# A change to a kernel

A Trainium2 kernel in Tile for eight cores. Each change is traced through the code before it is run; then its result is given, and at the end why.

## The inputs

From the reference program:

~~~python
kernel_name = 'mk_prb_d1_jaxref_r8_639fe7'
~~~

The reference program's inputs, by name, type and shape, before any split over the cores:

~~~text
L0_attn_x: bfloat16 [32, 256, 128]
L0_attn_W_el: bfloat16 [128, 24]
L0_attn_b_el: bfloat16 [24]
L0_attn_W_le: bfloat16 [24, 128]
L0_attn_b_le: bfloat16 [128]
L0_ffn_router_w: bfloat16 [8, 128]
L0_ffn_w1: bfloat16 [8, 512, 128]
L0_ffn_b1: bfloat16 [8, 512]
L0_ffn_w2: bfloat16 [8, 128, 512]
L0_ffn_b2: bfloat16 [8, 128]
~~~

## The kernel

This version passes the check below.

~~~python
import numpy as np
import ml_dtypes
import concourse.bass as bass
from concourse import mybir
from concourse.libnrt import (
    TRN2_NUM_CORES_PER_NODE,
    PhysicalAddress,
    get_dma_mask_from_physical,
    logical_to_physical_core_id,
)
F32 = mybir.dt.float32
BF16 = mybir.dt.bfloat16
ALU = mybir.AluOpType
ACTF = mybir.ActivationFunctionType
AX = mybir.AxisListType
ENG = mybir.EngineType
P = 128
NC = 8
E = 8
J = 8
CHUNKS = [(0, 4), (4, 2), (6, 2)]
LAG = 5
AHEAD = 4
U = 3
C = 128
NODE = TRN2_NUM_CORES_PER_NODE
_A = np.array([[1, 1, 1, 0, 1, 1, 1, 0, 0, 0, 1, 1], [1, 1, 0, 1, 1, 1, 0, 0, 0, 1, 1, 0], [1, 0, 1, 1, 1, 0, 0, 0, 1, 1, 0, 1], [0, 1, 1, 1, 0, 0, 0, 1, 1, 0, 1, 1], [0, 0, 0, 0, 1, 1, 1, 1, 1, 1, 1, 1], [1, 1, 1, 1, 0, 0, 0, 0, 0, 0, 0, 0], [0, 0, 0, 0, 1, 1, 1, 1, 0, 0, 0, 0], [1, 1, 0, 0, 1, 1, 0, 0, 1, 1, 0, 0], [1, 0, 1, 0, 1, 0, 1, 0, 1, 0, 1, 0], [0, 1, 0, 1, 0, 1, 0, 1, 0, 1, 0, 1], [1, 0, 0, 1, 1, 0, 0, 1, 1, 0, 0, 1], [0, 1, 1, 0, 0, 1, 1, 0, 0, 1, 1, 0]], dtype=np.float32)
def input_shard_spec():
    return {}
def _const_f32():
    out = np.zeros((128, 117), np.float64)
    ka = np.abs(np.fft.fftfreq(128)).astype(np.float32).astype(np.float64) + 1e-8
    out[:, 0] = -0.5 * ka
    out[:, 1] = -0.1 * ka * ka
    out[:, 2] = np.pi - ka
    out[:, 3] = np.pi / 2 + ka
    lx = np.log(np.array([2.0, 4.0, 8.0, 16.0, 32.0]))
    n = 5.0
    den = n * np.sum(lx * lx) - np.sum(lx) ** 2
    out[:, 4:9] = -(n * lx - np.sum(lx)) / den
    out[:, 9:17] = np.arange(8)
    for g in range(4):
        out[g:96:4, 17 + g] = 1.0
    for j in range(8):
        out[j:64:8, 21 + j] = 1.0
    flat = np.arange(8)[None, :] * 128 + np.arange(128)[:, None]
    for i, size in enumerate((4, 16, 64, 256, 1024)):
        out[:, 29 + 8 * i : 37 + 8 * i] = (flat < size) / size
        out[:, 69 + 8 * i : 77 + 8 * i] = flat < size
    out[:8, 109:117] = np.eye(8)
    return out.astype(np.float32)
def _const_cas():
    k = np.arange(128)
    ang = 2 * np.pi * np.outer(k, k) / 128
    cas = np.cos(ang) + np.sin(ang)
    return np.concatenate([cas, cas - cas[:, 0:1]], axis=1).astype(np.float32)
def _const_bf16():
    out = np.zeros((128, 3, 128), np.float32)
    out[:, 0, :] = np.eye(128)
    H = np.concatenate([_A.T, np.eye(12, dtype=np.float32)], axis=1)
    for g in range(4):
        for jj in range(12):
            for i in range(24):
                out[i * 4 + g, 1, jj * 4 + g] = H[jj, i]
            for i in range(12):
                out[jj * 4 + g, 2, i * 4 + g] = 1.0
    return out.astype(ml_dtypes.bfloat16)
def kernel(tc, ins, outs):
    nc = tc.nc
    ins = {k: v[tuple(slice(None) for _ in v.shape)] for k, v in ins.items()}
    x = ins["L0_attn_x"]
    w_el, b_el = ins["L0_attn_W_el"], ins["L0_attn_b_el"]
    w_le, b_le = ins["L0_attn_W_le"], ins["L0_attn_b_le"]
    rw, w1, b1 = ins["L0_ffn_router_w"], ins["L0_ffn_w1"], ins["L0_ffn_b1"]
    w2, b2 = ins["L0_ffn_w2"], ins["L0_ffn_b2"]
    out = outs[0][:, :, :]
    cf_d = nc.inline_tensor(_const_f32(), "ecc_cf")
    cs_d = nc.inline_tensor(_const_cas(), "ecc_cas")
    cb_d = nc.inline_tensor(_const_bf16(), "ecc_cb")
    v = nc.vector
    a = nc.scalar
    import contextlib
    with contextlib.ExitStack() as st:
        const = st.enter_context(tc.tile_pool(name="const", bufs=1))
        work = st.enter_context(tc.tile_pool(name="work", bufs=1))
        hpool = st.enter_context(tc.tile_pool(name="hpool", bufs=12))
        xpool = st.enter_context(tc.tile_pool(name="xpool", bufs=4))
        dram = st.enter_context(tc.tile_pool(name="dram", bufs=1, space=bass.MemoryType.DRAM))
        ph = st.enter_context(tc.tile_pool(name="ph", bufs=4, space=bass.MemoryType.PSUM))
        py = st.enter_context(tc.tile_pool(name="py", bufs=2, space=bass.MemoryType.PSUM))
        pm = st.enter_context(tc.tile_pool(name="pm", bufs=2, space=bass.MemoryType.PSUM))
        st.enter_context(tc.manual_schedule(engines={ENG.PE, ENG.DVE, ENG.Activation, ENG.Pool, ENG.SP}))
        def misc(shape, dt):
            return pm.tile(shape, dt, tag="m", name="m")
        xh = work.tile([8, C], BF16, name="xh")
        cf = const.tile([P, 117], F32, name="cf")
        cas = const.tile([P, 256], F32, name="cas")
        cb = const.tile([P, 3, P], BF16, name="cb")
        W1n = work.tile([P, E, 4, C], BF16, name="w1n")
        W2n = work.tile([P, E, 512], BF16, name="w2n")
        W1p = [work.tile([P, 4, C], BF16, name=f"w1p{e}") for e in range(E)]
        w1v = w1.rearrange("e (p k) c -> p e k c", k=4)
        w2v = w2.rearrange("e c f -> c e f")
        b1b = const.tile([P, E, 4], BF16, name="b1b")
        rwT = const.tile([P, E], BF16, name="rwT")
        wel = const.tile([P, 24], BF16, name="wel")
        bel = const.tile([1, 24], BF16, name="bel")
        ble = const.tile([1, C], BF16, name="ble")
        wle = const.tile([P, C], BF16, name="wle")
        b2r = const.tile([64, C], BF16, name="b2r")
        x_core = x.flatten_outer_dims().rearrange("(r t) c -> r t c", r=NC)
        xa = work.tile([P, 4, C], BF16, name="xa")
        xb = work.tile([P, 2, 2, C], BF16, name="xb")
        xs = [xa[:], xb[:, 0], xb[:, 1]]
        xtile = lambda j: xa[:, j, :] if j < 4 else xb[:, (j - 4) // 2, j % 2, :]
        with nc.allow_non_contiguous_dma(reason="small strided loads"):
            a.dma_start(out=cb[:], in_=cb_d[:, :, :])
            a.dma_start(out=W1n[:, 0], in_=w1v[:, 0])
            pid = nc.sync.partition_id()
            nc.sync.dma_start(
                out=xa[:], in_=x_core[bass.ds(pid, 1), 0:512, :].rearrange("r (p j) c -> (r p) j c", j=4)
            )
            nc.sync.dma_start(
                out=xb[:], in_=x_core[bass.ds(pid, 1), 512:1024, :].rearrange("r (h p j) c -> p (r h) j c", h=2, j=2)
            )
            a.dma_start(out=W2n[:, 0], in_=w2v[:, 0])
            a.dma_start(out=b1b[:], in_=b1.rearrange("e (p k) -> p e k", k=4))
            nc.sync.dma_start(out=rwT[:], in_=rw.rearrange("e c -> c e"))
            nc.sync.dma_start(out=cf[:], in_=cf_d[:, :])
            for e0, e1 in ((1, 2), (2, 4), (4, 6), (6, 8)):
                nc.sync.dma_start(out=W1n[:, e0:e1], in_=w1v[:, e0:e1])
                nc.sync.dma_start(out=W2n[:, e0:e1], in_=w2v[:, e0:e1])
            nc.sync.dma_start(out=cas[:], in_=cs_d[:, :])
            nc.gpsimd.dma_start(out=xh[:], in_=x[0, 0:8, :])
            nc.gpsimd.dma_start(out=wel[:], in_=w_el[:, :])
            nc.gpsimd.dma_start(out=bel[:], in_=b_el.unsqueeze(0))
            nc.gpsimd.dma_start(out=ble[:], in_=b_le.unsqueeze(0))
            nc.gpsimd.memset(wle[:], 0.0)
            nc.gpsimd.dma_start(out=wle[0:96, :], in_=w_le.unsqueeze(1).broadcast_to([24, 4, C]))
            nc.gpsimd.dma_start(out=b2r[:], in_=b2.unsqueeze(1).broadcast_to([E, 8, C]))
        ident = cb[:, 0, :]
        ones_f = const.tile([P, P], F32, name="ones_f")
        ones_b = const.tile([P, P], BF16, name="ones_b")
        epsT = const.tile([P, 1], F32, name="epsT")
        XN = work.tile([P, J, C], BF16, name="XN")
        v.memset(ones_b[:], 1.0)
        v.memset(epsT[:], 1e-5)
        v.memset(XN[:, :, 0:1], 1.0)
        v.memset(ones_f[:], 1.0)
        a.preload_act_table_set("natural_log_exp_and_others")
        warm = ph.tile([P, 512], F32, name="h", tag="h")
        for i in range(24):
            nc.tensor.matmul(warm[:, 0:128], lhsT=ones_b[:], rhs=ones_b[:], start=True, stop=True)
        load = {"s": 0.0, "v": 0.0}
        done = set()
        def pick(cs, cv, first=None):
            k = first if first and "G" not in done else "s" if load["s"] + cs <= load["v"] + cv else "v"
            load[k] += cs if k == "s" else cv
            return k
        def copy(dst, src, k):
            if k == "s":
                a.copy(dst, src)
            else:
                v.tensor_copy(dst, src)
        W1T, W2T = {}, {}
        def shift_w(e, eng):
            eng.tensor_tensor(out=W1p[e][:, :, 1:C], in0=W1n[:, e, :, 1:C],
                              in1=W1n[:, e, :, 0:1].broadcast_to([P, 4, C - 1]), op=ALU.subtract)
            eng.tensor_copy(W1p[e][:, :, 0:1], b1b[:, e, :].unsqueeze(2))
        def transposes(t, o, src):
            for k in range(4):
                nc.tensor.transpose(t[:, o + k, :], src(k), ident)
        def prep_w(e):
            t = misc([P, 8, P], BF16)
            transposes(t, 4, lambda k: W2n[:, e, :].rearrange("c (p k) -> c k p", k=4)[:, k, :])
            transposes(t, 0, lambda k: W1p[e][:, k, :])
            wt = work.tile([P, 8, P], BF16, name=f"wt{e}")
            copy(wt[:], t[:], pick(0.9, 0.6, "v"))
            W1T[e], W2T[e] = wt[:, 0:4, :], wt[:, 4:8, :]
        mv = work.tile([P, J, 2], F32, name="mv")
        rstd = work.tile([P, J], F32, name="rstd")
        xnTh = [work.tile([P, 512], BF16, name=f"xnT{h}") for h in range(2)]
        xTh = [work.tile([P, 512], BF16, name=f"xT{h}") for h in range(2)]
        xnT = [xnTh[0][:], xnTh[1][:, 0:256], xnTh[1][:, 256:512]]
        st6 = work.tile([P, J + 1, 6], F32, name="st6")
        mvh = work.tile([8, 2], F32, name="mvh")
        rh = work.tile([8, 1], F32, name="rh")
        s8 = work.tile([8, C], F32, name="s8")
        def raw_transpose(h):
            t = misc([P, 4, P], BF16)
            transposes(t, 0, lambda k: xtile(4 * h + k))
            return t
        def stats(js):
            for j in js:
                v.bn_stats(st6[:, j, :], xtile(j))
            for j in js:
                v.bn_aggr(mv[:, j, :], st6[:, j, :])
        def rs(dst, var, eps):
            a.activation(dst, var, ACTF.Ln, bias=eps, scale=1.0)
            a.activation(dst, dst, ACTF.Exp, scale=-0.5)
        def normalize(j):
            v.tensor_scalar(out=XN[:, j, 1:C], in0=xtile(j)[:, 1:C], scalar1=mv[:, j, 0:1],
                            scalar2=rstd[:, j : j + 1], op0=ALU.subtract, op1=ALU.mult)
        B = [P, J, E]
        rt = misc([P, 72], F32)
        flat = lambda t: t[:].rearrange("p j t -> p (j t)")
        tr = ph.tile([P, 4, P], BF16, name="h", tag="h")
        transposes(tr, 0, lambda k: xtile(k))
        a.copy(xTh[0][:], flat(tr))
        shift_w(0, v)
        stats(range(4))
        tw = ph.tile([P, 8, P], BF16, name="h", tag="h")
        wt0 = work.tile([P, 8, P], BF16, name="wt0")
        W1T[0], W2T[0] = wt0[:, 0:4, :], wt0[:, 4:8, :]
        transposes(tw, 4, lambda k: W2n[:, 0, :].rearrange("c (p k) -> c k p", k=4)[:, k, :])
        transposes(tw, 0, lambda k: W1p[0][:, k, :])
        rs(rstd[:, 0:4], mv[:, 0:4, 1], epsT[:])
        a.copy(wt0[:], tw[:])
        v.bn_stats(st6[0:8, J, :], xh[:])
        v.bn_stats(st6[:, 4, :], xtile(4))
        v.bn_aggr(mvh[:], st6[0:8, J, :])
        v.bn_aggr(mv[:, 4, :], st6[:, 4, :])
        tr1 = ph.tile([P, 4, P], BF16, name="h", tag="h")
        transposes(tr1, 0, lambda k: xtile(4 + k))
        for e in range(1, E):
            shift_w(e, nc.gpsimd)
        tn = misc([P, 4, P], BF16)
        warm = ph.tile([P, 512], F32, name="h", tag="h")
        nc.tensor.matmul(rt[:, 64:72], lhsT=ones_b[:], rhs=rwT[:], start=True, stop=True)
        for j in range(4):
            nc.tensor.matmul(rt[:, 8 * j : 8 * j + 8], lhsT=xTh[0][:, j * P : j * P + P], rhs=rwT[:], start=True, stop=True)
        for i in range(8):
            nc.tensor.matmul(warm[:, 0:128], lhsT=ones_b[:], rhs=ones_b[:], start=True, stop=True)
        for j in range(4):
            normalize(j)
            nc.tensor.transpose(tn[:, j, :], XN[:, j, :], ident)
        a.copy(xnTh[0][:], flat(tn))
        v.tensor_copy(xTh[1][:], flat(tr1))
        for j in range(4):
            nc.tensor.matmul(rt[:, 32 + 8 * j : 40 + 8 * j], lhsT=xTh[1][:, j * P : j * P + P], rhs=rwT[:], start=True, stop=True)
        stats((5, 6, 7))
        rs(rstd[:, 4:8], mv[:, 4:8, 1], epsT[:])
        rs(rh[:], mvh[:, 1:2], epsT[0:8, :])
        acc = work.tile([P, J, C], F32, name="acc")
        ob = [work.tile([P, n, C], BF16, name=f"ob{c}") for c, (_, n) in enumerate(CHUNKS)]
        G = work.tile(B, F32, name="G")
        GT = work.tile([64, P], BF16, name="GT")
        gd = dram.tile([E, J * P], BF16, name="gd")
        gBh = [work.tile([P, E - U, 512], BF16, name=f"gB{h}") for h in range(2)]
        gB = [gBh[0][:], gBh[1][:, :, 0:256], gBh[1][:, :, 256:512]]
        Cm = work.tile([P, P], BF16, name="Cm")
        CWg = work.tile([P, 4, P], BF16, name="CWg")
        welf = const.tile([P, 24], F32, name="welf")
        corr = work.tile([P, 256], BF16, name="corr")
        wlg = const.tile([P, 4, C], BF16, name="wlg")
        b2g = const.tile([64, J, C], BF16, name="b2g")
        nc.gpsimd.memset(CWg[:], 0.0)
        nc.gpsimd.tensor_copy(welf[:], wel[:])
        nc.gpsimd.tensor_tensor(out=wlg[:], in0=wle[:].unsqueeze(1).broadcast_to([P, 4, C]),
                                in1=cf[:, 17:21].unsqueeze(2).broadcast_to([P, 4, C]), op=ALU.mult)
        nc.gpsimd.tensor_tensor(out=b2g[:], in0=b2r[:].unsqueeze(1).broadcast_to([64, J, C]),
                                in1=cf[0:64, 21:29].unsqueeze(2).broadcast_to([64, J, C]), op=ALU.mult)
        def second_half():
            t = misc([P, 4, P], BF16)
            for j in range(4, 8):
                normalize(j)
                nc.tensor.transpose(t[:, j - 4, :], XN[:, j, :], ident)
                yield 0.23
            v.tensor_copy(xnTh[1][:], t[:].rearrange("p j t -> p (j t)"))
            done.add("xn1")
            yield 0.33
        def router():
            L = work.tile(B, F32, name="L")
            S = work.tile([P, J], F32, name="S")
            T1 = work.tile(B, F32, name="T1")
            OH = work.tile(B, F32, name="OH")
            EX = work.tile(B, F32, name="EX")
            Z = work.tile([P, J], F32, name="Z")
            M8 = work.tile(B, F32, name="M8")
            IX = work.tile(B, mybir.dt.uint16, name="IX")
            bj = lambda t: t.unsqueeze(1).broadcast_to(B)
            be = lambda t: t.unsqueeze(2).broadcast_to(B)
            v.tensor_tensor(out=T1[:], in0=bj(rt[:, 64:72]), in1=be(mv[:, :, 0]), op=ALU.mult)
            yield 0.26
            v.tensor_tensor(out=L[:], in0=rt[:, 0:64].rearrange("p (j e) -> p j e", e=E), in1=T1[:], op=ALU.subtract)
            yield 0.26
            for j in range(J):
                v.max(M8[:, j, :], L[:, j, :])
            yield 0.6
            v.tensor_tensor(out=T1[:], in0=L[:], in1=be(M8[:, :, 0]), op=ALU.subtract)
            for j in range(J):
                v.max_index(IX[:, j, :], M8[:, j, :], L[:, j, :])
                if j == 3:
                    v.tensor_tensor(out=T1[:], in0=T1[:], in1=be(rstd[:]), op=ALU.mult)
            a.activation(EX[:], T1[:], ACTF.Exp)
            yield 1.2
            v.tensor_tensor(out=OH[:], in0=bj(cf[:, 9:17]), in1=be(IX[:, :, 0]), op=ALU.is_equal)
            v.tensor_tensor(out=L[:], in0=bj(cf[:, 9:17]), in1=be(IX[:, :, 1]), op=ALU.is_equal)
            v.tensor_reduce(out=Z[:], in_=EX[:], axis=AX.X, op=ALU.add)
            v.tensor_tensor(out=OH[:], in0=OH[:], in1=L[:], op=ALU.add)
            yield 0.6
            v.tensor_tensor(out=EX[:], in0=EX[:], in1=OH[:], op=ALU.mult)
            yield 0.26
            v.tensor_reduce(out=S[:], in_=EX[:], axis=AX.X, op=ALU.add)
            yield 0.26
            v.scalar_tensor_tensor(out=S[:], in0=Z[:], scalar=1e-9, in1=S[:], op0=ALU.mult, op1=ALU.add)
            yield 0.2
            v.reciprocal(S[:], S[:])
            yield 0.25
            v.tensor_tensor(out=G[:], in0=EX[:], in1=be(S[:]), op=ALU.mult)
            gb = work.tile([P, E, J], BF16, name="gb")
            v.tensor_copy(gb[:], G[:].rearrange("p j e -> p e j"))
            done.add("G")
            yield 0.5
            yield 0.3
            t2 = misc([64, P], BF16)
            nc.tensor.transpose(t2[:], gb[:].rearrange("p e j -> p (e j)"), ident)
            v.tensor_copy(GT[:], t2[:])
            nc.sync.dma_start(out=gd[:].rearrange("e (j p) -> (e j) p", j=J), in_=GT[:])
            for e0, e1 in ((U, U + 1), (U + 1, E)):
                for h in range(2):
                    nc.sync.dma_start(out=gBh[h][:, e0 - U : e1 - U, :],
                                      in_=gd[e0:e1, h * 512 : h * 512 + 512].unsqueeze(0).broadcast_to([P, e1 - e0, 512]))
            yield 0.3
        def fractal():
            D5 = [P, 5, 8]
            b5 = lambda t: t.unsqueeze(1).broadcast_to(D5)
            sT = work.tile([P, 8], F32, name="sT")
            pr = work.tile(D5, F32, name="pr")
            mean = work.tile([P, 5], F32, name="mean")
            ly = work.tile([P, 5], F32, name="ly")
            D = work.tile([P, 1], F32, name="D")
            wd = work.tile([P, 1], F32, name="wd")
            ar = work.tile([P, 2], F32, name="ar")
            v.tensor_scalar(out=s8[:], in0=xh[:], scalar1=mvh[:, 0:1], scalar2=rh[:], op0=ALU.subtract, op1=ALU.mult)
            yield 0.5
            t = misc([P, 512], F32)
            nc.tensor.matmul(t[:, 0:8], lhsT=s8[:], rhs=cf[0:8, 109:117], start=True, stop=True)
            v.tensor_copy(sT[:], t[:, 0:8])
            yield 0.26
            v.tensor_tensor(out=pr[:], in0=b5(sT[:]), in1=cf[:, 29:69].rearrange("p (i r) -> p i r", r=8), op=ALU.mult)
            yield 0.5
            nc.tensor.matmul(t[:, 64:104], lhsT=ones_f[:], rhs=pr[:].rearrange("p i r -> p (i r)"), start=True, stop=True)
            yield 0.2
            v.tensor_reduce(out=mean[:], in_=t[:, 64:104].rearrange("p (i r) -> p i r", r=8), axis=AX.X, op=ALU.add)
            yield 0.26
            v.tensor_tensor(out=pr[:], in0=b5(sT[:]), in1=mean[:].unsqueeze(2).broadcast_to(D5), op=ALU.is_gt)
            yield 0.26
            v.tensor_tensor(out=pr[:], in0=pr[:], in1=cf[:, 69:109].rearrange("p (i r) -> p i r", r=8), op=ALU.mult)
            yield 0.5
            nc.tensor.matmul(t[:, 128:168], lhsT=ones_f[:], rhs=pr[:].rearrange("p i r -> p (i r)"), start=True, stop=True)
            yield 0.2
            v.tensor_reduce(out=ly[:], in_=t[:, 128:168].rearrange("p (i r) -> p i r", r=8), axis=AX.X, op=ALU.add)
            yield 0.2
            v.tensor_scalar_max(ly[:], ly[:], 1.0)
            yield 0.2
            a.activation(ly[:], ly[:], ACTF.Ln)
            yield 0.5
            v.tensor_tensor(out=ly[:], in0=ly[:], in1=cf[:, 4:9], op=ALU.mult)
            yield 0.2
            v.tensor_reduce(out=D[:], in_=ly[:], axis=AX.X, op=ALU.add)
            yield 0.2
            v.tensor_scalar(out=D[:], in0=D[:], scalar1=1.0, scalar2=2.0, op0=ALU.max, op1=ALU.min)
            yield 0.2
            v.tensor_scalar(out=wd[:], in0=D[:], scalar1=0.2, scalar2=1.0, op0=ALU.mult, op1=ALU.add)
            v.scalar_tensor_tensor(out=ar[:], in0=cf[:, 0:2], scalar=D[:], in1=cf[:, 2:4], op0=ALU.mult, op1=ALU.add)
            yield 0.26
            v.tensor_tensor(out=wd[:], in0=wd[:], in1=D[:], op=ALU.mult)
            yield 0.2
            v.tensor_scalar(out=ar[:], in0=ar[:], scalar1=wd[:], scalar2=None, op0=ALU.subtract)
            yield 0.2
            a.activation(ar[:], ar[:], ACTF.Sin)
            load["s"] += 1.3
            nc.tensor.matmul(t[:, 256:280], lhsT=cas[:, 0:128], rhs=welf[:], start=True, stop=True)
            yield 1.5
            f = work.tile([P, 1], F32, name="f")
            v.tensor_tensor(out=f[:], in0=ar[:, 0:1], in1=ar[:, 1:2], op=ALU.mult)
            yield 0.2
            vv = work.tile([P, 24], F32, name="vv")
            v.tensor_scalar(out=vv[:], in0=t[:, 256:280], scalar1=f[:], scalar2=1.0 / 128, op0=ALU.mult, op1=ALU.mult)
            cs = work.tile([P, P], F32, name="cs")
            v.tensor_scalar(out=cs[:], in0=cas[:, 0:128], scalar1=f[:], scalar2=1.0 / 128, op0=ALU.mult, op1=ALU.mult)
            yield 0.6
            t4 = misc([P, 160], F32)
            nc.tensor.matmul(t4[:, 128:152], lhsT=cas[:, 128:256], rhs=vv[:], start=True, stop=False)
            nc.tensor.matmul(t4[:, 128:152], lhsT=ident[0:1, :], rhs=bel[:], start=False, stop=True)
            nc.tensor.matmul(t4[:, 0:128], lhsT=cas[:, 128:256], rhs=cs[:], start=True, stop=False)
            nc.tensor.matmul(t4[:, 0:128], lhsT=ident[0:1, :], rhs=ble[:], start=False, stop=True)
            yield 0.4
            for g in range(4):
                v.tensor_copy(CWg[:, g, g:96:4], t4[:, 128:152])
            v.tensor_copy(Cm[:], t4[:, 0:128])
            yield 0.6
        def golay():
            t = misc([P, 512], F32)
            parts = [xnTh[g // 2][:, (g % 2) * 256 : (g % 2) * 256 + 256] for g in range(4)]
            for g in range(4):
                nc.tensor.matmul(t[:, 0:256], lhsT=CWg[:, g, :], rhs=parts[g], start=(g == 0), stop=(g == 3))
            yield 0.8
            bits = work.tile([P, 256], BF16, name="bits")
            v.tensor_scalar(out=bits[:], in0=t[:, 0:256], scalar1=0.0, scalar2=None, op0=ALU.is_gt)
            yield 0.6
            nc.tensor.matmul(t[:, 256:512], lhsT=cb[:, 1, :], rhs=bits[:], start=True, stop=True)
            yield 0.5
            syn = work.tile([P, 256], BF16, name="syn")
            v.tensor_scalar(out=syn[:], in0=t[:, 256:512], scalar1=0.5, scalar2=None, op0=ALU.is_gt)
            yield 0.6
            t3 = misc([P, 256], F32)
            nc.tensor.matmul(t3[:], lhsT=cb[:, 2, :], rhs=syn[:], start=True, stop=True)
            yield 0.5
            fix = work.tile([P, 256], BF16, name="fix")
            v.scalar_tensor_tensor(out=fix[:], in0=t3[:], scalar=3.5, in1=syn[:], op0=ALU.is_le, op1=ALU.mult)
            yield 0.4
            v.tensor_tensor(out=corr[:], in0=bits[:], in1=fix[:], op=ALU.not_equal)
            yield 0.3
        yacc, opened = {}, set()
        def acc_mm(c, q, lhsT, rhs, last=False):
            nc.tensor.matmul(yacc[c][:, q, :], lhsT=lhsT, rhs=rhs, start=c not in opened, stop=last, skip_group_check=True)
            opened.add(c)
        def base(c):
            j0, n = CHUNKS[c]
            for q in range(n):
                j = j0 + q
                acc_mm(c, q, xnT[c][:, q * P : q * P + P], Cm[:])
                acc_mm(c, q, corr[:, (j % 2) * P : (j % 2) * P + P], wlg[:, j // 2, :])
                acc_mm(c, q, GT[:], b2g[:, j, :])
        def gated(e, c):
            if e < U:
                return xnT[c]
            w = CHUNKS[c][1] * P
            xg = xpool.tile([P, 512], BF16, name="xg", tag="xg")
            v.tensor_tensor(out=xg[:, 0:w], in0=xnT[c], in1=gB[c][:, e - U, :], op=ALU.mult)
            load["v"] += 0.34 * w / 512
            return xg
        def ffn1(e, c, u, xin):
            w = CHUNKS[c][1] * P
            pk = 512 // w
            t = ph.tile([P, 512], F32, name="h", tag="h")
            for i in range(pk):
                nc.tensor.matmul(t[:, i * w : i * w + w], lhsT=W1T[e][:, u * pk + i, :], rhs=xin[:, 0:w], start=True, stop=True)
            hs = hpool.tile([P, 512], BF16, name="hs", tag="hs")
            if pick(0.48, 0.6, "s") == "s":
                a.activation(hs[:], t[:], ACTF.Relu)
            else:
                v.tensor_scalar_max(hs[:], t[:], 0.0)
            return hs
        def ffn2(e, c, q, hs, y, last):
            w = CHUNKS[c][1] * P
            pk = 512 // w
            for k in range(4):
                o = (k % pk) * w + q * P
                lhsT, rhs = hs[k // pk][:, o : o + P], W2T[e][:, k, :]
                if y is None:
                    acc_mm(c, q, lhsT, rhs, last and k == 3)
                else:
                    nc.tensor.matmul(y[:, q, :], lhsT=lhsT, rhs=rhs, start=(k == 0), stop=(k == 3))
        def gate(e, c, y):
            while "G" not in done:
                next(bg)
            j0, n = CHUNKS[c]
            for q in range(n):
                j = j0 + q
                in1 = xs[c][:, q, :] if e == 0 else acc[:, j, :]
                v.scalar_tensor_tensor(out=acc[:, j, :], in0=y[:, q, :], scalar=G[:, j, e : e + 1], in1=in1,
                                       op0=ALU.mult, op1=ALU.add)
                load["v"] += 0.26
        def finish_chunk(c):
            j0, n = CHUNKS[c]
            v.tensor_tensor(out=ob[c][:], in0=yacc[c][:], in1=acc[:, j0 : j0 + n, :], op=ALU.add)
        def background():
            yield from router()
            yield from second_half()
            yield from fractal()
            yield from golay()
        bg = background()
        credit = 0.0
        def pump(t):
            nonlocal credit
            credit += t
            while credit > 0:
                d = next(bg, None)
                if d is None:
                    credit = 0.0
                    return
                credit -= d
                load["v"] += 0.6 * d
        blocks = [(e, c) for c in (0, 1) for e in range(U)] + [(e, c) for e in range(U, E) for c in (0, 1)]
        blocks += [(e, 2) for e in range(E)]
        units = [(e, c, u) for e, c in blocks for u in range(CHUNKS[c][1])]
        start = {b: units.index((*b, 0)) for b in blocks}
        prep_at = {0: 1, 4: 2, 12: 3}
        for e in range(U, E - 1):
            prep_at[start[e, 0]] = e + 1
        xin, hs, y = {}, {}, {}
        for s in range(len(units) + LAG):
            if s + AHEAD < len(units):
                e, c, u = units[s + AHEAD]
                if u == 0 or s == 0:
                    xin[e, c] = gated(e, c)
            if s in prep_at:
                prep_w(prep_at[s])
            if s < len(units):
                e, c, u = units[s]
                while c and "xn1" not in done:
                    next(bg)
                if (e, c) not in xin:
                    xin[e, c] = gated(e, c)
                hs[e, c, u] = ffn1(e, c, u, xin[e, c])
            if s >= LAG:
                e, c, q = units[s - LAG]
                n = CHUNKS[c][1]
                if q == 0:
                    if e < U:
                        y[c] = py.tile([P, n, C], F32, name="y", tag="y")
                    elif e == U:
                        yacc[c] = py.tile([P, n, C], F32, name="y", tag="y")
                        y[c] = None
                        if c == 2:
                            base(2)
                    if c < 2 and e == E - 1:
                        base(c)
                ffn2(e, c, q, [hs[e, c, u] for u in range(n)], y[c], e == E - 1)
                if q == n - 1:
                    if y[c] is not None:
                        gate(e, c, y[c])
                    if e == E - 1:
                        finish_chunk(c)
            pump(0.5)
        out_core = out.flatten_outer_dims().rearrange("(r t) c -> r t c", r=NC)
        rx = [work.tile([P, NC - 1, n, C], BF16, name=f"rx{c}") for c, (_, n) in enumerate(CHUNKS)]
        with tc.collective(replica_groups=[list(range(NC))], shared_outs=[t[:] for t in rx], sems=len(CHUNKS)) as cc:
            for c, (j0, n) in enumerate(CHUNKS):
                dst = out_core[:, j0 * P : (j0 + n) * P, :].rearrange("r (p j) c -> p r j c", j=n)
                for arm in tc.SwitchCoreId([ENG.Pool, ENG.SP], n=4 * NODE):
                    lg = arm.logical
                    rank = lg % NC
                    chip0 = lg - rank
                    phys = [logical_to_physical_core_id(chip0 % NODE + r, arm.node_id_4 & 1, trn_type="TRN2") for r in range(NC)]
                    if rank != 0:
                        pa = PhysicalAddress.from_phys(phys[0])
                        mask = get_dma_mask_from_physical(phys[rank], phys[0])
                        cc.remote_dma(rx[c][:, rank - 1, :, :], ob[c][:], remote_sem=cc.sems[c],
                                      pid=pa.pnc, routing_id=pa.rid, dma_engine_mask=mask)
                    else:
                        if c == 0:
                            cc.wait_entry_barrier(synchronizes=[])
                        m = sum(bin(get_dma_mask_from_physical(phys[r], phys[0])).count("1") for r in range(1, NC))
                        nc.sync.dma_start(out=dst[:, 0], in_=ob[c][:])
                        cc.wait_inc(cc.sems[c], m, acquire=[rx[c][:]])
                        nc.sync.dma_start(out=dst[:, 1:NC], in_=rx[c][:])
~~~

## The check

Each version is built for the chip and then run in the instruction-level simulator with its race detector on. The run must end, and the outputs must be finite and agree with the reference within bounds. A version can fail by a data race, a semaphore race, a deadlock, NaN or inf, wrong values, a read of memory that it has not written, or a refusal by the build. The simulator fills memory that was never written with NaN and refuses most reads of bytes that still belong to an earlier tile. Tile gives a tile its slot at its first write; tiles of one tag take their slots in the order in which the code first writes them, while other ready work may be reordered; a deadlock over slots is found when the kernel is built.

## Change 1, to the kernel above

~~~diff
--- before.py
+++ after.py
@@ -151,11 +151,14 @@
         warm = ph.tile([P, 512], F32, name="h", tag="h")
         for i in range(24):
             nc.tensor.matmul(warm[:, 0:128], lhsT=ones_b[:], rhs=ones_b[:], start=True, stop=True)
-        load = {"s": 0.0, "v": 0.0}
+        load = {"s": 0.0, "v": 1.0}
         done = set()
         def pick(cs, cv, first=None):
             k = first if first and "G" not in done else "s" if load["s"] + cs <= load["v"] + cv else "v"
-            load[k] += cs if k == "s" else cv
+            if k == "s":
+                load["s"] += cs
+            else:
+                busy(cv)
             return k
         def copy(dst, src, k):
             if k == "s":
@@ -264,64 +267,74 @@
             t = misc([P, 4, P], BF16)
             for j in range(4, 8):
                 normalize(j)
-                nc.tensor.transpose(t[:, j - 4, :], XN[:, j, :], ident)
-                yield 0.23
+                yield 0.23, 0
+            yield 0, 2
+            transposes(t, 0, lambda k: XN[:, 4 + k, :])
+            yield 0, 1
             v.tensor_copy(xnTh[1][:], t[:].rearrange("p j t -> p (j t)"))
             done.add("xn1")
-            yield 0.33
+            yield 0.33, 0
         def router():
             L = work.tile(B, F32, name="L")
             S = work.tile([P, J], F32, name="S")
             T1 = work.tile(B, F32, name="T1")
             OH = work.tile(B, F32, name="OH")
             EX = work.tile(B, F32, name="EX")
+            EX2 = work.tile(B, F32, name="EX2")
             Z = work.tile([P, J], F32, name="Z")
             M8 = work.tile(B, F32, name="M8")
             IX = work.tile(B, mybir.dt.uint16, name="IX")
             bj = lambda t: t.unsqueeze(1).broadcast_to(B)
             be = lambda t: t.unsqueeze(2).broadcast_to(B)
             v.tensor_tensor(out=T1[:], in0=bj(rt[:, 64:72]), in1=be(mv[:, :, 0]), op=ALU.mult)
-            yield 0.26
+            yield 0.14, 0
             v.tensor_tensor(out=L[:], in0=rt[:, 0:64].rearrange("p (j e) -> p j e", e=E), in1=T1[:], op=ALU.subtract)
-            yield 0.26
+            yield 0.14, 0
             for j in range(J):
                 v.max(M8[:, j, :], L[:, j, :])
-            yield 0.6
+                if j % 2:
+                    yield 0.15, 0
             v.tensor_tensor(out=T1[:], in0=L[:], in1=be(M8[:, :, 0]), op=ALU.subtract)
+            yield 0.14, 0
             for j in range(J):
                 v.max_index(IX[:, j, :], M8[:, j, :], L[:, j, :])
-                if j == 3:
+                if j == 1:
                     v.tensor_tensor(out=T1[:], in0=T1[:], in1=be(rstd[:]), op=ALU.mult)
+                if j % 2:
+                    yield 0.2, 0
             a.activation(EX[:], T1[:], ACTF.Exp)
-            yield 1.2
             v.tensor_tensor(out=OH[:], in0=bj(cf[:, 9:17]), in1=be(IX[:, :, 0]), op=ALU.is_equal)
+            yield 0.14, 0
             v.tensor_tensor(out=L[:], in0=bj(cf[:, 9:17]), in1=be(IX[:, :, 1]), op=ALU.is_equal)
+            yield 0.14, 0
+            v.tensor_tensor(out=OH[:], in0=OH[:], in1=L[:], op=ALU.add)
+            yield 0.14, 1
+            v.tensor_tensor(out=EX2[:], in0=EX[:], in1=OH[:], op=ALU.mult)
+            yield 0.14, 0
             v.tensor_reduce(out=Z[:], in_=EX[:], axis=AX.X, op=ALU.add)
-            v.tensor_tensor(out=OH[:], in0=OH[:], in1=L[:], op=ALU.add)
-            yield 0.6
-            v.tensor_tensor(out=EX[:], in0=EX[:], in1=OH[:], op=ALU.mult)
-            yield 0.26
-            v.tensor_reduce(out=S[:], in_=EX[:], axis=AX.X, op=ALU.add)
-            yield 0.26
+            yield 0.14, 0
+            v.tensor_reduce(out=S[:], in_=EX2[:], axis=AX.X, op=ALU.add)
+            yield 0.14, 0
             v.scalar_tensor_tensor(out=S[:], in0=Z[:], scalar=1e-9, in1=S[:], op0=ALU.mult, op1=ALU.add)
-            yield 0.2
+            yield 0.1, 0
             v.reciprocal(S[:], S[:])
-            yield 0.25
-            v.tensor_tensor(out=G[:], in0=EX[:], in1=be(S[:]), op=ALU.mult)
+            yield 0.12, 0
             gb = work.tile([P, E, J], BF16, name="gb")
-            v.tensor_copy(gb[:], G[:].rearrange("p j e -> p e j"))
+            v.tensor_tensor(out=gb[:].rearrange("p e j -> p j e"), in0=EX2[:], in1=be(S[:]), op=ALU.mult)
+            yield 0.14, 0
+            v.tensor_tensor(out=G[:], in0=EX2[:], in1=be(S[:]), op=ALU.mult)
             done.add("G")
-            yield 0.5
-            yield 0.3
+            yield 0.14, 1
             t2 = misc([64, P], BF16)
             nc.tensor.transpose(t2[:], gb[:].rearrange("p e j -> p (e j)"), ident)
+            yield 0, 1
             v.tensor_copy(GT[:], t2[:])
             nc.sync.dma_start(out=gd[:].rearrange("e (j p) -> (e j) p", j=J), in_=GT[:])
             for e0, e1 in ((U, U + 1), (U + 1, E)):
                 for h in range(2):
                     nc.sync.dma_start(out=gBh[h][:, e0 - U : e1 - U, :],
                                       in_=gd[e0:e1, h * 512 : h * 512 + 512].unsqueeze(0).broadcast_to([P, e1 - e0, 512]))
-            yield 0.3
+            yield 0.13, 0
         def fractal():
             D5 = [P, 5, 8]
             b5 = lambda t: t.unsqueeze(1).broadcast_to(D5)
@@ -332,87 +345,117 @@
             D = work.tile([P, 1], F32, name="D")
             wd = work.tile([P, 1], F32, name="wd")
             ar = work.tile([P, 2], F32, name="ar")
+            yield 0, 10
             v.tensor_scalar(out=s8[:], in0=xh[:], scalar1=mvh[:, 0:1], scalar2=rh[:], op0=ALU.subtract, op1=ALU.mult)
-            yield 0.5
+            yield 0.26, 2
             t = misc([P, 512], F32)
             nc.tensor.matmul(t[:, 0:8], lhsT=s8[:], rhs=cf[0:8, 109:117], start=True, stop=True)
+            yield 0, 1
             v.tensor_copy(sT[:], t[:, 0:8])
-            yield 0.26
+            yield 0.07, 0
             v.tensor_tensor(out=pr[:], in0=b5(sT[:]), in1=cf[:, 29:69].rearrange("p (i r) -> p i r", r=8), op=ALU.mult)
-            yield 0.5
+            yield 0.11, 2
             nc.tensor.matmul(t[:, 64:104], lhsT=ones_f[:], rhs=pr[:].rearrange("p i r -> p (i r)"), start=True, stop=True)
-            yield 0.2
+            yield 0, 1
             v.tensor_reduce(out=mean[:], in_=t[:, 64:104].rearrange("p (i r) -> p i r", r=8), axis=AX.X, op=ALU.add)
-            yield 0.26
+            yield 0.11, 0
             v.tensor_tensor(out=pr[:], in0=b5(sT[:]), in1=mean[:].unsqueeze(2).broadcast_to(D5), op=ALU.is_gt)
-            yield 0.26
+            yield 0.11, 0
             v.tensor_tensor(out=pr[:], in0=pr[:], in1=cf[:, 69:109].rearrange("p (i r) -> p i r", r=8), op=ALU.mult)
-            yield 0.5
+            yield 0.11, 2
             nc.tensor.matmul(t[:, 128:168], lhsT=ones_f[:], rhs=pr[:].rearrange("p i r -> p (i r)"), start=True, stop=True)
-            yield 0.2
+            yield 0, 1
             v.tensor_reduce(out=ly[:], in_=t[:, 128:168].rearrange("p (i r) -> p i r", r=8), axis=AX.X, op=ALU.add)
-            yield 0.2
+            yield 0.11, 0
             v.tensor_scalar_max(ly[:], ly[:], 1.0)
-            yield 0.2
+            yield 0.07, 2
             a.activation(ly[:], ly[:], ACTF.Ln)
-            yield 0.5
+            yield 0, 2
             v.tensor_tensor(out=ly[:], in0=ly[:], in1=cf[:, 4:9], op=ALU.mult)
-            yield 0.2
+            yield 0.07, 0
             v.tensor_reduce(out=D[:], in_=ly[:], axis=AX.X, op=ALU.add)
-            yield 0.2
+            yield 0.07, 0
             v.tensor_scalar(out=D[:], in0=D[:], scalar1=1.0, scalar2=2.0, op0=ALU.max, op1=ALU.min)
-            yield 0.2
+            yield 0.07, 0
             v.tensor_scalar(out=wd[:], in0=D[:], scalar1=0.2, scalar2=1.0, op0=ALU.mult, op1=ALU.add)
             v.scalar_tensor_tensor(out=ar[:], in0=cf[:, 0:2], scalar=D[:], in1=cf[:, 2:4], op0=ALU.mult, op1=ALU.add)
-            yield 0.26
+            yield 0.2, 0
             v.tensor_tensor(out=wd[:], in0=wd[:], in1=D[:], op=ALU.mult)
-            yield 0.2
+            yield 0.07, 0
             v.tensor_scalar(out=ar[:], in0=ar[:], scalar1=wd[:], scalar2=None, op0=ALU.subtract)
-            yield 0.2
+            yield 0.13, 2
             a.activation(ar[:], ar[:], ACTF.Sin)
-            load["s"] += 1.3
+            load["s"] += 1.5
             nc.tensor.matmul(t[:, 256:280], lhsT=cas[:, 0:128], rhs=welf[:], start=True, stop=True)
-            yield 1.5
+            yield 0, 4
             f = work.tile([P, 1], F32, name="f")
             v.tensor_tensor(out=f[:], in0=ar[:, 0:1], in1=ar[:, 1:2], op=ALU.mult)
-            yield 0.2
+            yield 0.07, 0
             vv = work.tile([P, 24], F32, name="vv")
             v.tensor_scalar(out=vv[:], in0=t[:, 256:280], scalar1=f[:], scalar2=1.0 / 128, op0=ALU.mult, op1=ALU.mult)
+            yield 0.15, 0
             cs = work.tile([P, P], F32, name="cs")
             v.tensor_scalar(out=cs[:], in0=cas[:, 0:128], scalar1=f[:], scalar2=1.0 / 128, op0=ALU.mult, op1=ALU.mult)
-            yield 0.6
+            yield 0.26, 2
             t4 = misc([P, 160], F32)
             nc.tensor.matmul(t4[:, 128:152], lhsT=cas[:, 128:256], rhs=vv[:], start=True, stop=False)
             nc.tensor.matmul(t4[:, 128:152], lhsT=ident[0:1, :], rhs=bel[:], start=False, stop=True)
             nc.tensor.matmul(t4[:, 0:128], lhsT=cas[:, 128:256], rhs=cs[:], start=True, stop=False)
             nc.tensor.matmul(t4[:, 0:128], lhsT=ident[0:1, :], rhs=ble[:], start=False, stop=True)
-            yield 0.4
+            yield 0, 2
             for g in range(4):
                 v.tensor_copy(CWg[:, g, g:96:4], t4[:, 128:152])
+            yield 0.35, 0
             v.tensor_copy(Cm[:], t4[:, 0:128])
-            yield 0.6
-        def golay():
+            yield 0.2, 2
             t = misc([P, 512], F32)
             parts = [xnTh[g // 2][:, (g % 2) * 256 : (g % 2) * 256 + 256] for g in range(4)]
             for g in range(4):
                 nc.tensor.matmul(t[:, 0:256], lhsT=CWg[:, g, :], rhs=parts[g], start=(g == 0), stop=(g == 3))
-            yield 0.8
+            yield 0, 2
             bits = work.tile([P, 256], BF16, name="bits")
             v.tensor_scalar(out=bits[:], in0=t[:, 0:256], scalar1=0.0, scalar2=None, op0=ALU.is_gt)
-            yield 0.6
+            yield 0.33, 2
             nc.tensor.matmul(t[:, 256:512], lhsT=cb[:, 1, :], rhs=bits[:], start=True, stop=True)
-            yield 0.5
+            yield 0, 2
             syn = work.tile([P, 256], BF16, name="syn")
             v.tensor_scalar(out=syn[:], in0=t[:, 256:512], scalar1=0.5, scalar2=None, op0=ALU.is_gt)
-            yield 0.6
+            yield 0.33, 2
             t3 = misc([P, 256], F32)
             nc.tensor.matmul(t3[:], lhsT=cb[:, 2, :], rhs=syn[:], start=True, stop=True)
-            yield 0.5
+            yield 0, 2
             fix = work.tile([P, 256], BF16, name="fix")
             v.scalar_tensor_tensor(out=fix[:], in0=t3[:], scalar=3.5, in1=syn[:], op0=ALU.is_le, op1=ALU.mult)
-            yield 0.4
+            yield 0.4, 0
             v.tensor_tensor(out=corr[:], in0=bits[:], in1=fix[:], op=ALU.not_equal)
-            yield 0.3
+            done.add("corr")
+            yield 0.2, 0
+        STEP = 0.53
+        clock = {"v": 0.5, "step": 0}
+        streams = {"router": [router(), 0], "xn1": [second_half(), 0], "fractal": [fractal(), 0]}
+        def busy(t):
+            clock["v"] = max(clock["v"], clock["step"] * STEP) + t
+            load["v"] += t
+        def advance(name):
+            d = next(streams[name][0], None)
+            if d is None:
+                del streams[name]
+            else:
+                busy(d[0])
+                streams[name][1] = clock["step"] + d[1]
+        def pump():
+            clock["v"] = max(clock["v"], clock["step"] * STEP)
+            while True:
+                ran = False
+                for name in list(streams):
+                    if streams[name][1] <= clock["step"] and clock["v"] < (clock["step"] + 1) * STEP:
+                        advance(name)
+                        ran = True
+                if not ran:
+                    break
+        def need(what, name):
+            while what not in done:
+                advance(name)
         yacc, opened = {}, set()
         def acc_mm(c, q, lhsT, rhs, last=False):
             nc.tensor.matmul(yacc[c][:, q, :], lhsT=lhsT, rhs=rhs, start=c not in opened, stop=last, skip_group_check=True)
@@ -430,7 +473,7 @@
             w = CHUNKS[c][1] * P
             xg = xpool.tile([P, 512], BF16, name="xg", tag="xg")
             v.tensor_tensor(out=xg[:, 0:w], in0=xnT[c], in1=gB[c][:, e - U, :], op=ALU.mult)
-            load["v"] += 0.34 * w / 512
+            busy(0.34 * w / 512)
             return xg
         def ffn1(e, c, u, xin):
             w = CHUNKS[c][1] * P
@@ -455,35 +498,17 @@
                 else:
                     nc.tensor.matmul(y[:, q, :], lhsT=lhsT, rhs=rhs, start=(k == 0), stop=(k == 3))
         def gate(e, c, y):
-            while "G" not in done:
-                next(bg)
+            need("G", "router")
             j0, n = CHUNKS[c]
             for q in range(n):
                 j = j0 + q
                 in1 = xs[c][:, q, :] if e == 0 else acc[:, j, :]
                 v.scalar_tensor_tensor(out=acc[:, j, :], in0=y[:, q, :], scalar=G[:, j, e : e + 1], in1=in1,
                                        op0=ALU.mult, op1=ALU.add)
-                load["v"] += 0.26
+                busy(0.26)
         def finish_chunk(c):
             j0, n = CHUNKS[c]
             v.tensor_tensor(out=ob[c][:], in0=yacc[c][:], in1=acc[:, j0 : j0 + n, :], op=ALU.add)
-        def background():
-            yield from router()
-            yield from second_half()
-            yield from fractal()
-            yield from golay()
-        bg = background()
-        credit = 0.0
-        def pump(t):
-            nonlocal credit
-            credit += t
-            while credit > 0:
-                d = next(bg, None)
-                if d is None:
-                    credit = 0.0
-                    return
-                credit -= d
-                load["v"] += 0.6 * d
         blocks = [(e, c) for c in (0, 1) for e in range(U)] + [(e, c) for e in range(U, E) for c in (0, 1)]
         blocks += [(e, 2) for e in range(E)]
         units = [(e, c, u) for e, c in blocks for u in range(CHUNKS[c][1])]
@@ -493,6 +518,7 @@
             prep_at[start[e, 0]] = e + 1
         xin, hs, y = {}, {}, {}
         for s in range(len(units) + LAG):
+            clock["step"] = s
             if s + AHEAD < len(units):
                 e, c, u = units[s + AHEAD]
                 if u == 0 or s == 0:
@@ -501,8 +527,8 @@
                 prep_w(prep_at[s])
             if s < len(units):
                 e, c, u = units[s]
-                while c and "xn1" not in done:
-                    next(bg)
+                if c:
+                    need("xn1", "xn1")
                 if (e, c) not in xin:
                     xin[e, c] = gated(e, c)
                 hs[e, c, u] = ffn1(e, c, u, xin[e, c])
@@ -518,6 +544,7 @@
                         if c == 2:
                             base(2)
                     if c < 2 and e == E - 1:
+                        need("corr", "fractal")
                         base(c)
                 ffn2(e, c, q, [hs[e, c, u] for u in range(n)], y[c], e == E - 1)
                 if q == n - 1:
@@ -525,7 +552,7 @@
                         gate(e, c, y[c])
                     if e == E - 1:
                         finish_chunk(c)
-            pump(0.5)
+            pump()
         out_core = out.flatten_outer_dims().rearrange("(r t) c -> r t c", r=NC)
         rx = [work.tile([P, NC - 1, n, C], BF16, name=f"rx{c}") for c, (_, n) in enumerate(CHUNKS)]
         with tc.collective(replica_groups=[list(range(NC))], shared_outs=[t[:] for t in rx], sems=len(CHUNKS)) as cc:
~~~

### Trace

1. The diff in order.
 - `load["v"]` starts at 1.0; `pick` charges DVE time through `busy`, defined further down in the function.
 - `second_half`: yields become (cost, delay) pairs, and the four transposes, still into one PSUM tag "m" tile, are grouped after the `normalize` loop.
 - `router`: new SBUF tile `EX2`; `gb` is computed from `EX2` directly; finer yields; the `t2` transpose, the `GT` copy and the DMAs into `gd` and `gBh` follow later yields.
 - `fractal`: new delays, with the old `golay` appended; it ends with `done.add("corr")`.
 - `STEP`, `clock`, three `streams`, `busy`, `advance`, `pump`, `need` replace the single `background` generator.
 - `gated` and `gate` call `busy`; `need` guards G, xn1 and corr; `pump()` is called once per step.

2. `router` arithmetic. `EX2 = EX*OH` is written before `S` reduces it and before `gb` and `G` read it. `Z` reduces the unmasked `EX`, as before. `T1*rstd` moves from j == 3 to j == 1, still after the subtraction and before Exp. `rstd[:, 4:8]` is written by `rs` before the loop. The `gb` output is a rearranged view of an SBUF tile with strides in the free dims only. This arithmetic closes.

3. `second_half`. `normalize(4..7)` write `XN` before `transposes(t, 0, lambda k: XN[:, 4 + k, :])`, which writes the whole [P,4,P] tile; the copy then reads it. `need("xn1", "xn1")` precedes `ffn1` for c > 0. Closes.

4. Which reads of the streams' products are guarded? `G` by `need("G", "router")`, `xnTh[1]` by `need("xn1", "xn1")`, `Cm` and `corr` by `need("corr", "fractal")`. `gBh` is written only by DMAs after `G`, two yields further into `router`. `gated` for e >= U reads `in1=gB[c][:, e - U, :]` with no `need`. Does the pump reach those DMAs in time? The schedule is pure Python and can be computed.

5. Units: (0,0), (1,0), (2,0) take 0–11; (0,1), (1,1), (2,1) take 12–17; (3,0) begins at 18. With `AHEAD = 4`, `gated(3, 0)` is emitted at the head of s = 14. The last pump before that is the one at s = 13.

6. Clock by hand; the limit in the pump is (s+1)·0.53.
 - s=0: `prep_w(1)` picks "v", clock 0.5+0.6 = 1.10; limit 0.53, nothing runs.
 - s=1: limit 1.06, nothing.
 - s=2: limit 1.59. router 0.14 → 1.24, xn1 0.23 → 1.47, fractal yields (0, 10) and is ready at 12, router 0.14 → 1.61.
 - s=3: limit 2.12. router 1.76, xn1 1.99, router 2.14.
 - s=4: `prep_w(2)` adds 0.6 → 2.74; limit 2.65, nothing.
 - s=5: limit 3.18. router 2.89, xn1 3.12, router 3.27. The four `max` yields are done.
 - s=6: limit 3.71. router 3.41, xn1 (tile j = 7) 3.64, router's first `max_index` pair 3.84.
 - s=7: limit 4.24. router 4.04, xn1 yields (0, 2), router 4.24. Floating rounding here may let one more pair run now instead of at s = 8; the sum after s = 8 is the same.

7. s=8: unit 3 is (0,0) with q = 3, so `gate(0, 0, ...)` drains router until `done` holds "G". The costs are 0.2 for the last pair, eight of 0.14 (two equalities, the OH add, EX2, Z, S, gb, G), 0.1 and 0.12: 1.54 in all, so the clock is 5.78. Router stops at `yield 0.14, 1` after `done.add("G")`, that is, before the `t2` transpose. Four gate operations add 1.04: clock 6.82, limit 4.77, nothing pumped.

8. s=9, 10, 11: limits 5.30, 5.83, 6.36 against a clock of at least 6.82, so no stream advances. Any `pick` of "v" would only raise the clock. No guard names router again, because "G" is already in `done`.

9. s=12: `need("xn1", "xn1")` advances xn1 only, +0.33 → 7.15. Unit 7 closes (1,0), and `gate` adds 1.04 → 8.19 against limit 6.89. s=13: limit 7.42, nothing. At the end of s = 13 router still stands before `nc.tensor.transpose(t2[:], ...)`.

10. s=14: `gated(3, 0)` emits `v.tensor_tensor(out=xg[:, 0:w], in0=xnT[c], in1=gB[c][:, e - U, :], op=ALU.mult)`, reading `gBh[0][:, 0, :]`. Is there an earlier write under that name? The only writers are the `nc.sync.dma_start(out=gBh[h][...])` calls in router, not yet traced. The tile has no memset and no other producer. Tile draws dependencies from accesses already traced, so this read has no writer to wait for, and the later DMA becomes a write after a read. The bytes were never written, and the tile has had no first write that would give it a slot.

11. Is the margin thin? Two router advances were needed, the second at least one step after the first. The first would have had to run by s = 12, and the closest pumps miss: 6.82 against 6.36 at s = 11, 8.19 against 6.89 at s = 12. The old credit pump gave router 0.5 per step without adding gate time, so it finished before s = 14.

12. Later reads. At s=14 the clock becomes 8.53, over 8.48 at s=15. Gating (2,0) at s=16 gives about 9.57, over the limits at s=16 and s=17. At s=18 `gated(3, 1)` reads `gBh[1][:, 0, 0:256]`, also before any DMA. The fault is met more than once.

13. Tag "m" slots: could a cycle come first? `rt`'s last read is the L operation at s = 2; `tn` is copied out before the loop. The xn1 tile opens and closes inside s = 12, after `prep_w(3)`. `fractal` waits until at least 12 and does not run before s = 14. So at most one stream tile is open beside a `prep_w` tile up to the fault. Afterwards `t` has its last read before `t4` is written, and the golay `t` before `t3`. No slot cycle is seen.

14. Weighing. SBUF growth is `EX2`, 256 bytes a partition, and small. The arithmetic and the PSUM tiles close. The unguarded read of `gBh` at s = 14 is fixed by the Python schedule on every run: a tile read before anything writes it. Were it executed, NaN would follow through `xg`, but the read itself is met first.

Verdict before the run: it reads memory that it has not written, or goes out of bounds (chance of passing: 4 in 100).

### Result

The version read memory that it had not written, or went out of bounds.

~~~text
concourse.bass_interp.WorkerFailure: Worker process crashed during simulation: 1 (exit code 1), 2 (exit code 1), 3 (exit code 1), 4 (exit code 1), 5 (exit code 1), 6 (exit code 1), 7 (exit code 1), 8 (exit code 1)
Worker 1 raised RuntimeError: Attempt to read data for sbuf tensor gB0_311 (id: 50) accessed memory that's uninitialized
(The other workers' errors are in this exception's `raised`, and on stderr.)
~~~

## Trying a fix

Steps 8 to 10 found this. The message's `gB0_311` (id 50) is `gBh[0]`, read by `gated(3, 0)` at s = 14 while router stands before `t2`. A repair must trace the gate DMAs before every `gated` with e >= U, including step 12's `gBh[1]` read.

~~~diff
--- before.py
+++ after.py
@@ -335,4 +335,5 @@
                     nc.sync.dma_start(out=gBh[h][:, e0 - U : e1 - U, :],
                                       in_=gd[e0:e1, h * 512 : h * 512 + 512].unsqueeze(0).broadcast_to([P, e1 - e0, 512]))
+            done.add("gB")
             yield 0.13, 0
         def fractal():
@@ -472,4 +473,5 @@
                 return xnT[c]
             w = CHUNKS[c][1] * P
+            need("gB", "router")
             xg = xpool.tile([P, 512], BF16, name="xg", tag="xg")
             v.tensor_tensor(out=xg[:, 0:w], in0=xnT[c], in1=gB[c][:, e - U, :], op=ALU.mult)
~~~

At s = 14 `need` runs the `t2` transpose, the `GT` copy and all five DMAs before the first gated read, and no later one can precede them. `t2` opens and closes there, so at most one fractal tile stands beside a `prep_w` tile in the two tag "m" slots. No space is added. `Cm` and `corr` keep their own guard and `GT` is written before any `base`. A fault hidden in the later fractal schedule is the remaining risk. Chance of passing: 90 in 100.

The patched version passed the check.

The run confirms that the two added lines close the uninitialised read and that the build and simulator accept the schedule after it; it was not run on a chip. The patch cures the fault: the gate DMAs now precede each gated read of `gBh` in the trace. It gives up pacing `router`'s tail by the clock: at s = 14 that tail is traced at once, with no step between its DMAs and the first multiply. The code shows no other place to mend.

## Why change 1 failed

The case turns on trace order: Tile draws a read's dependencies from accesses already traced, so a flag protects only what its generator has written before setting it. `done.add("G")` comes before the gate DMAs and says nothing of them. Before change 1, `pump(0.5)` gave `router` credit that gate work did not consume, which put the DMAs ahead of the read. A chip (not run) would be harmed: the code makes it multiply by whatever bytes lie there.

The trace in hindsight. Steps 6 to 10 decided it, and their clock values recount: 1.10 after step s = 0, 4.24 after 7, 5.78 and 6.82 in 8, 8.19 in 12. Step 12 of the trace holds too: unit 11, the last of (2,0), closes at s = 11 + 5 = 16, 8.53 + 1.04 = 9.57, and that exceeds the limits 9.01 and 9.54 at s = 16 and 17. The result settles that the build accepts the read and the simulator refuses it. Slot safety beyond the fault, which step 13 argued, is borne out too, since a deadlock over slots is found when the kernel is built and this version was built, as was the patched one.

To carry over. When background work is re-paced by a modelled clock, list every tile its generators write and check that each reader traced outside them comes after that write in the trace: either the order of the code already ensures it, as it does for `base(2)`, or a flag set after that write does. An earlier flag of the same generator does not ensure it.
